# A change to a kernel

A Trainium2 kernel in Tile. Each change is traced through the code before it is run; then its result is given, and at the end why.

## The inputs

The reference program's inputs, by name, type and shape:

~~~text
x: float32 [1250, 512]
src: int32 [40000]
dst: int32 [40000]
edge_attr_4: float32 [40000, 4]
edge_attr_8: float32 [40000, 8]
L0_gnn_W_up0: float32 [128, 128]
L0_gnn_W_up1: float32 [128, 128]
L0_gnn_W_mlp1: float32 [8, 64]
L0_gnn_W_mlp2: float32 [64, 64]
L0_gnn_W_mlp3: float32 [64, 64]
L0_gnn_W_mlp4: float32 [64, 512]
L0_gnn_W_out0: float32 [256, 128]
L0_gnn_W_out1: float32 [256, 128]
L0_ffn_ln_g: float32 [512]
L0_ffn_ln_b: float32 [512]
L0_ffn_wg_group: float32 [512, 4]
L0_ffn_wg_inner: float32 [4, 512, 8]
L0_ffn_W1: float32 [4, 8, 512, 256]
L0_ffn_b1: float32 [4, 8, 256]
L0_ffn_W2: float32 [4, 8, 256, 512]
L0_ffn_b2: float32 [4, 8, 512]
L0_ffn_gln_g: float32 [4, 512]
L0_ffn_gln_b: float32 [4, 512]
L1_gnn_W1: float32 [512, 1024]
L1_gnn_att_src1: float32 [4, 256]
L1_gnn_att_dst1: float32 [4, 256]
L1_gnn_b1: float32 [1024]
L1_gnn_W2: float32 [1024, 1024]
L1_gnn_att_src2: float32 [4, 256]
L1_gnn_att_dst2: float32 [4, 256]
L1_gnn_b2: float32 [1024]
L1_gnn_fcW: float32 [1024, 512]
L1_gnn_fcb: float32 [512]
L1_ffn_gate_weight: float32 [512, 16]
L1_ffn_w1: float32 [16, 512, 512]
L1_ffn_b1: float32 [16, 512]
L1_ffn_w2: float32 [16, 512, 512]
L1_ffn_b2: float32 [16, 512]
~~~

## The kernel

This version passes the check below. Parts that the changes do not touch are left out, as marked.

~~~python
from contextlib import ExitStack
import concourse.bass as bass
import concourse.tile as tile
from concourse import mybir
from concourse.masks import make_identity
from concourse._compat import with_exitstack
F32 = mybir.dt.float32
F16 = mybir.dt.float16
BF16 = mybir.dt.bfloat16
I32 = mybir.dt.int32
AF = mybir.ActivationFunctionType
ALU = mybir.AluOpType
AX = mybir.AxisListType
PSUM = bass.MemoryType.PSUM
DVE = mybir.EngineType.DVE
SP = mybir.EngineType.SP
N = 1250
P = 125
NC = 10
D = 512
KD = D // 128
E = 40000
EJ = E // P
WIN = 32
NW = -(-N // WIN)
GE = 256
GT = GE // 128
NG = E // GE + NW
CG = 128 // WIN
NS = -(-NG // CG)
# ... lines 31 to 38 left out
BC = 2
NB = NC // BC
BN = BC * P
# ... lines 42 to 53 left out
    return bass.AP(tensor=ap.tensor, offset=ap.offset, ap=[[0, rows], [1, n]])
def spread(eng, out, in_):
    n = out.shape[0]
    m = n - n % 16
    for rows in (slice(0, m), slice(m, n)):
        eng.dma_start(out[rows], in_[rows])
# ... lines 60 to 63 left out
        self.ident = const.tile([128, 128], F32, name="ident")
# ... lines 65 to 71 left out
    def transpose(self, out, in_):
        rows = in_.shape[0]
        self.nc.tensor.transpose(out, in_, self.ident[:rows, :rows])
    def ln_stats(self, pool, chunks, n, name):
        nc = self.nc
        mv = pool.tile([P, n, 2], F32, name=f"{name}_mv")
# ... lines 78 to 92 left out
    def rsqrt(self, pool, out, v, name):
        nc = self.nc
        n = v.shape[1]
        r = pool.tile([P, n], F32, name=f"{name}_r", bufs=2)
        nc.scalar.activation(r, v, AF.Ln, bias=self.eps[:P])
        nc.scalar.activation(r, r, AF.Exp, scale=-0.5)
        t = pool.tile([P, n], F32, name=f"{name}_t", bufs=2)
        nc.vector.tensor_tensor(t, r, r, op=ALU.mult)
        nc.vector.scalar_tensor_tensor(t, v, LN_EPS, t, op0=ALU.add, op1=ALU.mult)
        nc.vector.tensor_scalar(t, t, -0.5, 1.5, op0=ALU.mult, op1=ALU.add)
        nc.vector.tensor_tensor(out, r, t, op=ALU.mult)
    def ln_apply(self, dst, src, mv, r, i):
        self.nc.vector.tensor_scalar(dst, src, mv[:, i, 0:1], r[:, i:i + 1],
                                     op0=ALU.subtract, op1=ALU.mult)
def sort_edges(k, src, dst, attr4, attr8, sorted_d, first, then):
# ... lines 108 to 115 left out
    with ExitStack() as es:
        sp = es.enter_context(tc.tile_pool(name="sort", bufs=1, reuse_waits="tile"))
        ps = es.enter_context(tc.tile_pool(name="sort_ps", bufs=1, reuse_waits="tile", space=PSUM))
# ... lines 119 to 140 left out
        nc.gpsimd.iota(near, pattern=[[-2 * WIN, NW]], base=1, channel_multiplier=0,
                       allow_small_or_imprecise_dtypes=True)
# ... lines 143 to 170 left out
        pt = ps.tile([128, NW + 1], F32, name="pt")
        nc.tensor.matmul(pt, ones, tot, start=True, stop=True)
# ... lines 173 to 192 left out
        upto = sp.tile([128, NW], F32, name="upto")
        nc.vector.tensor_tensor_scan(upto, ones_c, ng, 0.0, op0=ALU.mult, op1=ALU.add)
# ... lines 195 to 199 left out
        nc.vector.tensor_scalar(q, q, float(NS0), None, op0=ALU.max)
        si = sp.tile([NS, 1], F32, name="si")
        nc.gpsimd.iota(si, pattern=[[0, 1]], base=0, channel_multiplier=1,
                       allow_small_or_imprecise_dtypes=True)
        ji = sp.tile([NS, CG], F32, name="ji")
        nc.gpsimd.iota(ji, pattern=[[1, CG]], base=0, channel_multiplier=0,
                       allow_small_or_imprecise_dtypes=True)
        pi = sp.tile([128, 1], F32, name="pi")
        nc.gpsimd.iota(pi, pattern=[[0, 1]], base=0, channel_multiplier=1,
                       allow_small_or_imprecise_dtypes=True)
# ... lines 210 to 218 left out
        nc.vector.scalar_tensor_tensor(g, none, float(E), g, op0=ALU.mult, op1=ALU.add)
# ... lines 220 to 222 left out
        for of, to in (("g1", "win1"), ("g", "win")):
# ... lines 224 to 235 left out
        nc.vector.tensor_reduce(gone, part, axis=AX.X, op=ALU.add)
# ... lines 237 to 247 left out
        to = cols[:, 3, :]
        nc.vector.tensor_tensor(to, home, tmp, op=ALU.add)
        nc.vector.tensor_tensor(tmp, on, none, op=ALU.max)
        nc.vector.scalar_tensor_tensor(to, tmp, FAR, to, op0=ALU.mult, op1=ALU.add)
# ... lines 252 to 282 left out
        ident = k.ident[:NS, :NS]
        def columns(t):
            return t[:, :, None].to_broadcast([NS, CG, WIN])
        wide = sp.tile([NS, 6, CG, WIN], F32, name="wide")
        for i, t in enumerate((on, to, back[:, 0, :], back[:, 1, :], back[:, 2, :], held)):
            nc.vector.tensor_copy(wide[:, i], columns(t))
        wide = wide.rearrange("s i j n -> s i (j n)")
# ... lines 290 to 326 left out
            before = sp.tile([P, P], F32, name="before")
            nc.vector.tensor_scalar(before, dif, 0.0, None, op0=ALU.is_gt)
            pre = ps.tile([P, NW], F32, name="pre")
# ... lines 330 to 347 left out
def up_projection(k, es, x, w, xup_d):
    tc, nc = k.tc, k.nc
    up = es.enter_context(tc.tile_pool(name="up", bufs=1, reuse_waits="tile"))
    ps = es.enter_context(tc.tile_pool(name="up_ps", bufs=2, reuse_waits="tile", space=PSUM))
    words = SW - D
    at = (NC - 1) * P // 4 * 4 + 4
# ... lines 354 to 361 left out
        row = diag[:, i, at + i - c * P:][:, :4 * words]
# ... lines 363 to 370 left out
        pt = ps.tile([128, 4, 128], F32, name="pt")
# ... lines 372 to 376 left out
        po = ps.tile([P, 4, 128], F32, name="po")
# ... lines 378 to 382 left out
def edge_sums(k, tables, sorted_d, xup_d, Ws, sums_d, zero, side):
# ... lines 384 to 392 left out
    with ExitStack() as es:
        cp = es.enter_context(tc.tile_pool(name="e_const", bufs=1, reuse_waits="tile"))
        ep = es.enter_context(tc.tile_pool(name="edges", bufs=2, reuse_waits="tile"))
        ps_a = es.enter_context(tc.tile_pool(name="e_psa", bufs=1, reuse_waits="tile", space=PSUM))
        ps_w = es.enter_context(tc.tile_pool(name="e_psw", bufs=2, reuse_waits="tile", space=PSUM))
        ps_m = es.enter_context(tc.tile_pool(name="e_psm", bufs=1, reuse_waits="tile", space=PSUM))
# ... lines 399 to 415 left out
        row = cp.tile([128, WIN], F32, name="row")
        nc.gpsimd.iota(row, pattern=[[1, WIN]], base=0, channel_multiplier=0,
                       allow_small_or_imprecise_dtypes=True)
        pa = ps_a.tile([128, 8, 128], F32, name="pa")
        pc = ps_a.tile([128, 3 * 512], F32, name="pc")
        pab = pa.rearrange("p (a b) d -> p a b d", a=2)
        pays, idxs, rows, hots, nets, made, outs = {}, {}, {}, {}, {}, {}, {}
# ... lines 423 to 430 left out
            idxs[s] = ep.tile([128, TT], I32, name="idx", bufs=3)
# ... lines 432 to 501 left out
        def sums(s, t, lo=-1, hi=3):
            oh = hots[s][1]
            ms = [made[s, t, j // 2][:, j % 2] for j in range(CG)]
            first, last = s == t == 0, t == GT - 1
# ... lines 506 to 536 left out
        def store(s):
            st = nc.gpsimd.indirect_dma_start(
# ... lines 539 to 657 left out
def out_projection(k, pool, ps, w, x, sums_d, c):
# ... lines 659 to 662 left out
    at = pool.tile([128, 8, P], F32, name="at", bufs=2)
    for h in range(2):
        pt = ps.tile([128, 4, 128], F32, name="pt", bufs=3)
# ... lines 666 to 668 left out
    po = ps.tile([P, 4, 128], F32, name="po", bufs=1)
# ... lines 670 to 677 left out
def adjacency(k, pool, ps, n, sums_d, nb_d, adjT_d, b):
# ... lines 679 to 689 left out
    for r in range(0, NC, 2):
        pt = ps.tile([128, 4, 128], F32, name="pt", bufs=n)[:P].rearrange("p (j i) n -> p j i n", j=2)
# ... lines 692 to 699 left out
def grouped_moe(k, x, sums_d, nb_d, adjT_d, finish, zs_d, W_out0, W_out1, ln_g, ln_b, wg_group, wg_inner,
                W1, b1, W2, b2, gln_g, gln_b):
    tc, nc = k.tc, k.nc
    G, EX, H = 4, 8, 256
    GX = G * EX
    HC = H // 128
    SL, TS, NT = MOE_SL, MOE_TS, MOE_NT
    HS = SL // 2
# ... lines 708 to 710 left out
    with ExitStack() as es:
        mp = es.enter_context(tc.tile_pool(name="moe", bufs=1, reuse_waits="tile"))
# ... lines 713 to 728 left out
        wp = sw.enter_context(tc.tile_pool(name="moe_w", bufs=6, reuse_waits="tile"))
# ... lines 730 to 736 left out
        with ExitStack() as s1:
            tc.keep_in_program_order(nc.scalar.preload_act_table_set("natural_log_exp_and_others"))
            tp = s1.enter_context(tc.tile_pool(name="moe_t", bufs=1, reuse_waits="tile"))
            ps = s1.enter_context(tc.tile_pool(name="moe_ps1", bufs=2, reuse_waits="tile", space=PSUM))
            w_out = out_weights(k, tp, W_out0, W_out1)
            wg = tp.tile([128, KD, G + GX], F32, name="wg")
# ... lines 743 to 755 left out
            pb = ps.tile([128, GX * HC + 2 * KD], F32, name="pl")
# ... lines 757 to 761 left out
            pb = ps.tile([P, GX], F32, name="pl")
# ... lines 763 to 770 left out
            nc.gpsimd.iota(dif, pattern=[[1, P]], base=0, channel_multiplier=-1,
                           allow_small_or_imprecise_dtypes=True)
            before = tp.tile([P, P], F32, name="before")
# ... lines 774 to 777 left out
            nc.gpsimd.iota(ti, pattern=[[0, 1]], base=0, channel_multiplier=1,
                           allow_small_or_imprecise_dtypes=True)
            ei = tp.tile([P, GX], F32, name="ei")
            nc.gpsimd.iota(ei, pattern=[[SL, GX]], base=0, channel_multiplier=0,
                           allow_small_or_imprecise_dtypes=True)
            lim = tp.tile([P, GX], F32, name="lim")
            nc.gpsimd.iota(lim, pattern=[[SL, GX]], base=SL, channel_multiplier=0,
                           allow_small_or_imprecise_dtypes=True)
            rev = tp.tile([P, EX], F32, name="rev")
            nc.gpsimd.iota(rev, pattern=[[-1, EX]], base=EX, channel_multiplier=0,
                           allow_small_or_imprecise_dtypes=True)
# ... lines 789 to 812 left out
            for blk in range(NB):
                cs = slice(blk * BC, (blk + 1) * BC)
                mv = tp.tile([P, BC, 2], F32, name="mv", bufs=2)
                for i in range(BC):
                    c = blk * BC + i
                    out_projection(k, tp, ps, w_out, x, sums_d, c)
                    st = tp.tile([P, 6], F32, name="st", bufs=4)
# ... lines 820 to 830 left out
                for i in range(BC):
# ... lines 832 to 837 left out
                    nT = tp.tile([128, KD, P], F32, name="nT", bufs=2)
                    nc.scalar.copy(nT, pn[:, :, :P])
                    pl = ps.tile([P, G + GX], F32, name="pl")
# ... lines 841 to 863 left out
                pr = ps.tile([P, BC * GX], F32, name="pl")
# ... lines 865 to 867 left out
                wide = [P, BC, GX]
# ... lines 869 to 877 left out
                for i in range(BC):
                    for j in range(4):
                        st = nc.gpsimd.indirect_dma_start(
# ... lines 881 to 887 left out
                if blk == 1:
                    pre = [load(e) for e in range(6)]
            pc = ps.tile([P, GX], F32, name="pl")
# ... lines 891 to 900 left out
            upto = tp.tile([P, GX], F32, name="upto")
# ... lines 902 to 911 left out
            pt = ps.tile([1, NT], F32, name="pl")
# ... lines 913 to 915 left out
            wide = [P, NC, GX]
# ... lines 917 to 951 left out
        with ExitStack() as s2:
            sp = s2.enter_context(tc.tile_pool(name="moe_s", bufs=3, reuse_waits="tile"))
            ps_z = s2.enter_context(tc.tile_pool(name="moe_psz", bufs=1, reuse_waits="tile", space=PSUM))
            ps_h = s2.enter_context(tc.tile_pool(name="moe_psh", bufs=2, reuse_waits="tile", space=PSUM))
            ps_o = s2.enter_context(tc.tile_pool(name="moe_pso", bufs=3, reuse_waits="tile", space=PSUM))
            ps_j = s2.enter_context(tc.tile_pool(name="moe_psj", bufs=1, reuse_waits="tile", space=PSUM))
            def rows(e):
# ... lines 959 to 969 left out
            def expert(turned, w1, w2, bias, halves, n, between, store):
# ... lines 971 to 981 left out
                for j in range(halves):
                    po = ps_o.tile([128, D], F32, name="po")
# ... lines 984 to 1004 left out
            with tc.If(some > 0):
                for c in range(NC):
                    for j in range(4):
                        st = nc.gpsimd.indirect_dma_start(
                            out=zs_d, out_offset=bass.IndirectOffsetOnAxis(ap=over_slot[:, c, j:j + 1],
                                                                          axis=0),
# ... lines 1011 to 1020 left out
                    b = sp.tile([128, HC], F32, name="b1")
# ... lines 1022 to 1027 left out
        with ExitStack() as s3:
            cp = s3.enter_context(tc.tile_pool(name="moe_c", bufs=2, reuse_waits="tile"))
            ps = s3.enter_context(tc.tile_pool(name="moe_ps3", bufs=1, reuse_waits="tile", space=PSUM))
            g, x1_d = finish()
            xT = g.xT
            ys, mTs, pms, pgs, ms, stats, xns, pts, phs, arows = {}, {}, {}, {}, {}, {}, {}, {}, {}, {}
# ... lines 1034 to 1040 left out
                pts[c] = ps.tile([128, 4, 128], F32, name="pt", bufs=2)
# ... lines 1042 to 1053 left out
            def gain(c):
                pgs[c] = [ps.tile([P, D], F32, name=f"pg{a}") for a in range(2)]
# ... lines 1056 to 1092 left out
            def gained(c):
                pg = pgs.pop(c)
# ... lines 1095 to 1097 left out
            def final(c):
                st = stats[c + 2]
# ... lines 1100 to 1104 left out
            def normed(c):
                st = stats[c + 2]
# ... lines 1107 to 1110 left out
                pts[-1 - c] = ps.tile([128, 4, 128], F32, name="pt", bufs=2)
# ... lines 1112 to 1127 left out
                stats[t] = cp.tile([P, 3, 4], F32, name="st", bufs=3)
# ... lines 1129 to 1170 left out
class Gat:
    def __init__(self, k, stack, xT, W, watts, a_d):
        tc, nc = k.tc, k.nc
        self.k, self.xT, self.watts, self.a_d, self.layer = k, xT, watts, a_d, 0
        pool = stack.enter_context(tc.tile_pool(name="gat", bufs=1, reuse_waits="tile", side="right"))
        self.wp = stack.enter_context(tc.tile_pool(name="gat_w", bufs=8, reuse_waits="tile", side="right"))
# ... lines 1177 to 1181 left out
    def load_w(self, W):
        kin, cols = W.shape[0] // 128, W.shape[1] // 512
        w = [[self.wp.tile([128, 512], F32, name="w") for _ in range(kin)] for _ in range(cols)]
# ... lines 1185 to 1188 left out
    def terms(self, pool, ps, tag, lo, hi):
        nc, layer = self.k.nc, self.layer
        n, kin = (hi - lo) * P, self.watts[layer].shape[1]
        pa = ps.tile([128, 4, 128], F32, name=tag, bufs=2).rearrange("p a b -> p (a b)")
        cs = slice(lo * P, hi * P)
        for i in range(kin):
            nc.tensor.matmul(pa[:8, :n], self.watts[layer][:, i, :], self.xT[:, i, cs], start=i == 0,
                             stop=i == kin - 1)
        row = pool.tile([8, 4 * P], F32, name="arow", bufs=2)
        nc.scalar.copy(row[:, :n], pa[:8, :n])
        nc.sync.dma_start(self.a_d[:, cs], row[:, :n])
        return row
    def columns(self, row, ps, tag, lo, hi):
        pa = ps.tile([128, 4, 128], F32, name=tag, bufs=2)
        for c in range(hi - lo):
            self.k.transpose(pa[:P, c, :8], row[:, c * P:(c + 1) * P])
        self.k.nc.scalar.copy(self.acol[:, lo:hi, :], pa[:P, :hi - lo, :8])
    def product(self, ps, tag, bufs, kin, half, c):
        ph = ps.tile([P, 512], F32, name=tag, bufs=bufs)
        for i in range(kin):
            self.k.nc.tensor.matmul(ph, self.xT[:, i, c * P:(c + 1) * P], self.w[half][i],
                                    start=i == 0, stop=i == kin - 1)
        return ph
# ... lines 1212 to 1221 stand in the diff
        kin = W.shape[0] // 128
        g.layer = layer
        if layer > 0:
# ... lines 1225 to 1240 stand in the diff
                    nbs[c] = np_.tile([P, N], BF16, name="nb")
                    spread(nc.sync, nbs[c], nb_d[c])
                for hd in range(lo, hi):
                    junk = np_.tile([P, N], BF16, name="junk", bufs=1)
                    nc.vector.tensor_tensor_reduce(junk, rows[hd], nbs[c], 1.0, -BIG, ALU.subtract,
                                                   ALU.max, mx[:, c, hd:hd + 1])
            def terms_rows(blk, rr, lo, hi):
                cs = slice(blk * BC, (blk + 1) * BC)
                n = hi - lo
                ad = acol[:, cs, HEADS + lo:HEADS + hi]
                mm = op.tile([P, BC, HEADS], F32, name="mm", bufs=2)[:, :, :n]
                nc.vector.tensor_tensor(mm, mx[:, cs, lo:hi], ad, op=ALU.add)
                nc.vector.scalar_tensor_tensor(mm, mm, 0.2, mm, op0=ALU.mult, op1=ALU.max)
                col = op.tile([P, HEADS, BC, 2], F32, name="col", bufs=2)
                cv = col[:, :n].rearrange("p h c a -> p c h a")
                nc.vector.tensor_tensor(cv[:, :, :, 0], ad, mm, op=ALU.subtract)
                nc.vector.scalar_tensor_tensor(cv[:, :, :, 1], ad, 0.2, mm, op0=ALU.mult,
                                               op1=ALU.subtract)
                n *= 2 * BC
                pt = ps_f.tile([128, 512], F32, name="pf")
                k.transpose(pt[:n, :P], col.rearrange("p h c a -> p (h c a)")[:, :n])
                rc = op.tile([BC * 8, P], F32, name="rc", bufs=2)
                nc.vector.tensor_copy(rc[:n], pt[:n, :P])
                r = r_d[(blk * HEADS + lo) * 2 * BC:(blk * HEADS + hi) * 2 * BC, :]
                nc.sync.dma_start(r, rc[:n])
                spread(nc.sync, rr[:, lo:hi].rearrange("p h c a n -> p (h c a n)"),
                       r.rearrange("r n -> (r n)")[None, :].to_broadcast([P, n * P]))
# ... lines 1268 to 1272 left out
            def logits(adjb, rr, hd):
                pT = []
                for half in range(2):
# ... lines 1276 to 1284 left out
                    pf = p.rearrange("p i c n -> p (i c n)")
# ... lines 1286 to 1289 left out
            def gathered(pT, hd, ps):
                for p in pT:
                    pf = p.rearrange("p i c n -> p (i c n)")
                    nc.scalar.activation(pf, pf, AF.Exp)
                o = op.tile([P, BC, HID], F32, name="o", bufs=2)
                po = [ps.tile([P, HID + 1], F32, name="po") for _ in range(BC)]
                for half, p in enumerate(pT):
                    for q in range(BC):
                        for i in range(HS):
                            c = half * HS + i
                            nc.tensor.matmul(po[q], p[:, i, q, :], h[:, c, hd, :],
                                             start=c == 0, stop=c == NC - 1)
                for q in range(BC):
                    rs = op.tile([P, 1], F32, name="rs")
                    nc.vector.tensor_scalar(rs, po[q][:, HID:], 1e-16, None, op0=ALU.add)
                    nc.vector.reciprocal(rs, rs)
                    nc.vector.tensor_scalar(o[:, q, :], po[q][:, :HID], rs, None, op0=ALU.mult)
                return o
            def turned(o, blk, hd, ps):
                pt = ps.tile([128, 2, BC, 128], F32, name="pt")
                for j in range(2):
                    for q in range(BC):
                        k.transpose(pt[:, j, q, :P], o[:, q, j * 128:(j + 1) * 128])
                for j in range(2):
                    nc.scalar.activation(
                        xT[:, 2 * hd + j, blk * BN:(blk + 1) * BN]
# ... lines 1316 to 1321 stand in the diff
                    spread(nc.sync, xc, x_d[c * P:(c + 1) * P, :])
                    nc.gpsimd.tensor_tensor(xc, xc, b, op=ALU.add)
                    pf = ps_f.tile([128, 512], F32, name="pf")
                    for i in range(KH):
                        nc.tensor.matmul(pf[:P], xT[:, i, c * P:(c + 1) * P], fw[i],
# ... lines 1327 to 1332 stand in the diff
                br = np_.tile([KH, 128], F32, name="br", bufs=1)
                nc.scalar.dma_start(br, bias.rearrange("(k p) -> k p", p=128))
                if layer > 0:
                    for lo in range(0, NC, 4):
                        hi = min(lo + 4, NC)
                        g.columns(g.terms(np_, ps_f, "pf", lo, hi), ps_f, "pf", lo, hi)
                for hd in range(HEADS):
                    spread((nc.scalar, nc.sync)[hd % 2], rows[hd], g.a_d[hd:hd + 1, :].to_broadcast([P, N]))
                nc.vector.tensor_scalar(ascol, acol[:, :, :HEADS], 0.2, None, op0=ALU.mult)
                pb = ps_f.tile([128, 512], F32, name="pf")
# ... lines 1343 to 1349 left out
                for c in range(BC):
                    maxes(c, 1, HEADS)
                terms_rows(0, ready[1], 1, HEADS)
                for half in range(2):
                    for c in range(0 if layer > 0 else 2 if half == 1 else NC, NC):
                        g.product_kept(g.product(ps_b, "ph", 3, kin, half, c), half, c)
            with ExitStack() as s3:
                ps_o = s3.enter_context(tc.tile_pool(name="gat_pso", bufs=4, reuse_waits="tile", space=PSUM))
                ps_t = s3.enter_context(tc.tile_pool(name="gat_pst", bufs=2, reuse_waits="tile", space=PSUM))
                if layer == 1:
# ... lines 1360 to 1365 stand in the diff
                    pT = ahead
                    if hd < BC and blk + 2 < NB and layer == 0:
                        maxes((blk + 2) * BC + hd, 0, HEADS)
                    if hd == 2 and blk + 1 < NB:
                        soon = block(blk + 1)
                        terms_rows(blk + 1, soon[1], 0, HEADS)
                    if hd == HEADS - 1:
                        ready = soon
                    if i + 1 < len(units):
                        ahead = logits(*ready, units[i + 1][1])
                    o = gathered(pT, hd, ps_o)
                    if before:
                        turned(*before, ps_t)
                        if layer == 1 and before[2] == HEADS - 1:
                            last(before[1])
                    before = o, blk, hd
# ... lines 1382 to 1460 stand in the diff
                nc.vector.max_index(at[:, i:i + 8], top[:, i:i + 8], cur)
                if i + 8 < CAP:
# ... lines 1463 to 1490 stand in the diff
            ps_x = s2.enter_context(tc.tile_pool(name="ec_psx", bufs=1, reuse_waits="tile", space=PSUM))
            ps_h = s2.enter_context(tc.tile_pool(name="ec_psh", bufs=1, reuse_waits="tile", space=PSUM))
            ps_o = s2.enter_context(tc.tile_pool(name="ec_pso", bufs=4, reuse_waits="tile", space=PSUM))
            def gather(e):
                g = gp.tile([HCAP, 2, D], F32, name="g")
                for j in range(2):
                    nc.gpsimd.indirect_dma_start(
                        out=g[:, j, :], out_offset=None, in_=n_d,
                        in_offset=bass.IndirectOffsetOnAxis(ap=idx[:, j, e:e + 1], axis=0))
                return g
            def turned(g):
                px = ps_x.tile([128, KD, 256], F32, name="px")
                for d in range(KD):
                    for j in range(2):
                        k.transpose(px[:, d, j * HCAP:(j + 1) * HCAP],
                                    g[:, j, d * 128:(d + 1) * 128])
# ... lines 1507 to 1518 stand in the diff
                hT = ep.tile([128, KH, CAP], F32, name="hT")
                for i in range(KH):
                    for d in range(KD):
                        nc.tensor.matmul(ph[:, i, :CAP], w1[:, d, i * 128:(i + 1) * 128], xg[:, d, :],
                                         start=d == 0, stop=d == KD - 1)
                for i in range(KH):
                    nc.scalar.activation(hT[:, i, :], ph[:, i, :CAP], AF.Gelu_apprx_tanh,
                                         bias=b1T[:, e * KH + i:e * KH + i + 1])
                if e + 1 < EX:
# ... lines 1528 to 1538 stand in the diff
                        in_=ye[:, j, :], in_offset=None, compute_op=ALU.add)
def top2(k, pool, logits, n, e, rev, hot, less):
    nc = k.nc
    shape = [P, n, e]
    left = pool.tile(shape, F32, name="t_left", bufs=2)
    t = pool.tile(shape, F32, name="t_h", bufs=2)
    best = []
    cur = logits
    for i in range(2):
        m = pool.tile([P, n], F32, name=f"t_m{i}", bufs=2)
        nc.vector.tensor_reduce(m, cur, axis=AX.X, op=ALU.max)
        nc.vector.tensor_tensor(t, cur, m[:, :, None].to_broadcast(shape), op=ALU.is_equal)
        nc.vector.tensor_tensor(t, t, rev[:, None, :].to_broadcast(shape), op=ALU.mult)
        r = pool.tile([P, n], F32, name=f"t_r{i}", bufs=2)
        nc.vector.tensor_reduce(r, t, axis=AX.X, op=ALU.max)
        nc.vector.tensor_tensor(hot[i], t, r[:, :, None].to_broadcast(shape), op=ALU.is_equal)
        if i == 0:
            nc.vector.scalar_tensor_tensor(left, hot[0], -BIG, cur, op0=ALU.mult, op1=ALU.add)
            cur = left
        best.append(m)
    nc.vector.tensor_tensor(less, best[1], best[0], op=ALU.subtract)
def att_products(k, pool, watts, layers):
    nc = k.nc
    HEADS, HID = 4, 256
    att, w = {}, {}
    def step(layer, i, j):
        W, att_src, att_dst, _ = layers[layer]
        if i == j == 0:
            att[layer] = pool.tile([128, 2, HEADS, HID], F32, name="att")
# ... lines 1568 to 1572 left out
        for hd in range(HEADS):
            junk = pool.tile([128, HID], F32, name="attj")
            nc.vector.scalar_tensor_tensor(
                junk, w[0][:, hd, :], 1.0, att[layer][:, j, hd, :], op0=ALU.mult, op1=ALU.mult,
                accum_out=watts[layer][:, i, j * HEADS + hd:j * HEADS + hd + 1])
    return [lambda layer=layer, i=i, j=j: step(layer, i, j) for layer in range(len(layers))
            for i in range(layers[layer][0].shape[0] // 128) for j in range(2)]
@with_exitstack
def kernel_body(
    ctx: ExitStack, tc: tile.TileContext,
# ... lines 1583 to 1585 left out
    gW1, att_src1, att_dst1, gb1, gW2, att_src2, att_dst2, gb2, fcW, fcb,
    gate_weight, ew1, eb1, ew2, eb2,
    out,
):
    nc = tc.nc
    const = ctx.enter_context(tc.tile_pool(name="const", bufs=1, reuse_waits="tile"))
    dram = ctx.enter_context(tc.tile_pool(name="dram", bufs=1, space=bass.MemoryType.DRAM))
    k = Ctx(tc, const)
    sorted_d = dram.tile([E + GE, PW], F32, name="sorted_d")
    xup_d = dram.tile([N, SW], F32, name="xup_d")
    sums_d = dram.tile([CARRY + 256, SUMS], F32, name="sums_d")
    nb_d = dram.tile([NC, P, N], BF16, name="nb_d")
    adjT_d = dram.tile([NB, P, NC, BN], F32, name="adjT_d")
    x1_d = dram.tile([N, D], F32, name="x1_d")
# ... lines 1600 to 1605 stand in the diff
    with ExitStack() as turned:
        with tc.tile_pool(name="xres", bufs=1, reuse_waits="tile") as xp:
            x = xp.tile([P, NC, D], F32, name="x")
            w_up = xp.tile([128, 2, 128], F32, name="w_up")
            k.keep = const
            def first():
                for c in range(0, NC, 2):
                    spread((nc.scalar, nc.sync)[c // 2 % 2], x[:, c:c + 2, :],
                           rearr_nodes(x_in)[:, c:c + 2, :])
                nc.sync.dma_start(w_up[:, 0, :], W_up0)
                nc.sync.dma_start(w_up[:, 1, :], W_up1)
            tables = sort_edges(k, src, dst, edge_attr_4, edge_attr_8, sorted_d, first,
                                lambda es: up_projection(k, es, x, w_up, xup_d))
            with tc.tile_pool(name="keep", bufs=1, reuse_waits="tile") as keep:
                zero = keep.tile([128, N], F32, name="zero")
                nc.gpsimd.memset(zero, 0.0)
                steps = att_products(k, keep, watts, layers)
# ... lines 1623 to 1625 left out
                    if 4 <= s < 4 + len(steps):
                        steps[s - 4]()
                edge_sums(k, tables, sorted_d, xup_d, (W_mlp1, W_mlp2, W_mlp3, W_mlp4), sums_d, zero,
                          side)
            def finish():
                xT = turned.enter_context(
                    tc.tile_pool(name="xT", bufs=1, reuse_waits="tile", side="right")).tile(
                    [128, 2 * KD, N], F32, name="xT")
                k.gat = Gat(k, turned, xT, gW1, watts, a_d)
# ... lines 1635 to 1642 stand in the diff
    'L0_gnn_W_mlp4', 'L0_gnn_W_out0', 'L0_gnn_W_out1',
    'L0_ffn_ln_g', 'L0_ffn_ln_b', 'L0_ffn_wg_group', 'L0_ffn_wg_inner', 'L0_ffn_W1', 'L0_ffn_b1',
    'L0_ffn_W2', 'L0_ffn_b2', 'L0_ffn_gln_g', 'L0_ffn_gln_b',
    'L1_gnn_W1', 'L1_gnn_att_src1', 'L1_gnn_att_dst1', 'L1_gnn_b1', 'L1_gnn_W2',
    'L1_gnn_att_src2', 'L1_gnn_att_dst2', 'L1_gnn_b2', 'L1_gnn_fcW', 'L1_gnn_fcb',
    'L1_ffn_gate_weight', 'L1_ffn_w1', 'L1_ffn_b1', 'L1_ffn_w2', 'L1_ffn_b2',
]
def kernel(**inputs):
    import numpy as np
# ... lines 1652 to 1655 left out
    for name in _INS:
        a = np.ascontiguousarray(inputs[name])
        arrays[f"in_{name}"] = a
        args.append(nc.dram_tensor(f"in_{name}", a.shape, mybir.dt.from_np(a.dtype),
                                   kind="ExternalInput").ap())
    args.append(nc.dram_tensor("out_x", (N, D), F32, kind="ExternalOutput").ap())
# ... lines 1662 to 1664 left out
~~~

## The check

Each version is built for the chip and then run in the instruction-level simulator with its race detector on. The run must end, and the outputs must be finite and agree with the reference within bounds. A version can fail by a data race, a semaphore race, a deadlock, NaN or inf, wrong values, a read of memory that it has not written, or a refusal by the build. The simulator fills memory that was never written with NaN and refuses most reads of bytes that still belong to an earlier tile. Tile gives a tile its slot at its first write; tiles of one tag take their slots in the order in which the code first writes them, while other ready work may be reordered; a deadlock over slots is found when the kernel is built.

## Change 1, to the kernel above

~~~diff
--- before.py
+++ after.py
@@ -1212,10 +1212,10 @@
     def product_kept(self, ph, half, c):
         self.k.nc.scalar.copy(self.h[:, c, 2 * half:2 * half + 2, 0:256],
                               ph.rearrange("p (a b) -> p a b", a=2))
-def gat(g, x_d, xo_d, nb_d, adjT_d, r_d, layers, fcW, fcb):
+def gat(g, x_d, xo_d, nb_d, adjT_d, r_d, layers, fcW, fcb, gate_weight, n_d, aff_d):
     k, xT, h, mx, acol = g.k, g.xT, g.h, g.mx, g.acol
     tc, nc = k.tc, k.nc
-    HEADS, HID = 4, 256
+    HEADS, HID, EX = 4, 256, 16
     KH = HEADS * HID // 128
     HS = NC // 2
     for layer, (W, _, _, bias) in enumerate(layers):
@@ -1225,16 +1225,17 @@
             g.w = g.load_w(W)
         with ExitStack() as sl:
             lp = sl.enter_context(tc.tile_pool(name="gat_l", bufs=1, reuse_waits="tile"))
-            rows = [lp.tile([P, N], F32, name=f"row{hd}") for hd in range(HEADS)]
             bT = lp.tile([128, KH], F32, name="bT")
             ascol = lp.tile([P, NC, HEADS], F32, name="ascol")
             if layer == 1:
                 b = lp.tile([P, D], F32, name="fcb")
                 spread(nc.scalar, b, bcast_rows(fcb, P))
-            np_ = sl.enter_context(tc.tile_pool(name="gat_nb", bufs=2, reuse_waits="tile"))
             bp = sl.enter_context(tc.tile_pool(name="gat_b", bufs=2, reuse_waits="tile"))
             ep = sl.enter_context(tc.tile_pool(name="gat_e", bufs=4, reuse_waits="tile"))
             op = sl.enter_context(tc.tile_pool(name="gat_o", bufs=4, reuse_waits="tile"))
+            rs = sl.enter_context(ExitStack())
+            np_ = rs.enter_context(tc.tile_pool(name="gat_nb", bufs=2, reuse_waits="tile"))
+            rows = [np_.tile([P, N], F32, name=f"row{hd}", bufs=1) for hd in range(HEADS)]
             nbs = {}
             def maxes(c, lo, hi):
                 if lo == 0:
@@ -1316,6 +1317,8 @@
                         .rearrange("p (q n) -> p q n", n=P), pt[:, j, :, :P], AF.Relu,
                         bias=bT[:, 2 * hd + j:2 * hd + j + 1])
             def last(blk):
+                mv = hp.tile([P, BC, 2], F32, name="mv")
+                xs = []
                 for q in range(BC):
                     c = blk * BC + q
                     xc = op.tile([P, D], F32, name="xc", bufs=2)
@@ -1327,6 +1330,44 @@
                                          start=i == 0, stop=i == KH - 1)
                     nc.vector.tensor_tensor(xc, pf[:P], xc, op=ALU.add)
                     spread(nc.sync, xo_d[c * P:(c + 1) * P, :], xc)
+                    st = hp.tile([P, 6], F32, name="st")
+                    nc.vector.bn_stats(st, xc)
+                    nc.vector.bn_aggr(mv[:, q, :], st)
+                    xs.append(xc)
+                r = hp.tile([P, BC], F32, name="r")
+                k.rsqrt(hp, r, mv[:, :, 1], "rf")
+                aff = hp.tile([P, BC, EX], F32, name="aff")
+                for q in range(BC):
+                    c = blk * BC + q
+                    n = hp.tile([P, D], F32, name="n")
+                    k.ln_apply(n, xs[q], mv, r, q)
+                    spread(nc.scalar, n_d[c * P:(c + 1) * P, :], n)
+                    pt = ps_f.tile([128, 512], F32, name="pf").rearrange("p (d n) -> p d n", d=KD)
+                    for d in range(KD):
+                        k.transpose(pt[:, d, :P], n[:, d * 128:(d + 1) * 128])
+                    nT = hp.tile([128, KD, P], F32, name="nT")
+                    nc.scalar.copy(nT, pt[:, :, :P])
+                    pl = ps_f.tile([128, 512], F32, name="pf")[:P, :EX]
+                    for d in range(KD):
+                        nc.tensor.matmul(pl, nT[:, d, :], wg[:, d, :], start=d == 0, stop=d == KD - 1)
+                    nc.vector.tensor_copy(aff[:, q, :], pl)
+                m = hp.tile([P, BC], F32, name="m")
+                wide = [P, BC, EX]
+                nc.vector.tensor_reduce(m, aff, axis=AX.X, op=ALU.max)
+                nc.vector.tensor_tensor(aff, aff, m[:, :, None].to_broadcast(wide), op=ALU.subtract)
+                nc.scalar.activation(aff, aff, AF.Exp)
+                nc.vector.tensor_reduce(m, aff, axis=AX.X, op=ALU.add)
+                nc.vector.reciprocal(m, m)
+                nc.vector.tensor_tensor(aff, aff, m[:, :, None].to_broadcast(wide), op=ALU.mult)
+                pa = ps_f.tile([128, 512], F32, name="pf").rearrange("p (q n) -> p q n", q=4)
+                for q in range(BC):
+                    k.transpose(pa[:EX, q, :P], aff[:, q, :])
+                at = hp.tile([EX, BC, P], F32, name="at")
+                nc.scalar.copy(at, pa[:EX, :BC, :P])
+                for q in range(BC):
+                    c = blk * BC + q
+                    o = c % HS * P
+                    nc.sync.dma_start(aff_d[c // HS * EX:(c // HS + 1) * EX, o:o + P], at[:, q, :])
             ps_f = sl.enter_context(tc.tile_pool(name="gat_psf", bufs=2, reuse_waits="tile", space=PSUM))
             with ExitStack() as s1:
                 ps_b = s1.enter_context(tc.tile_pool(name="gat_psb", bufs=3, reuse_waits="tile", space=PSUM))
@@ -1360,6 +1401,11 @@
                     fw = g.load_w(fcW)[0]
                 for c in range(BC, NC if layer == 1 else 2 * BC):
                     maxes(c, 0, HEADS)
+                if layer == 1:
+                    rs.close()
+                    hp = sl.enter_context(tc.tile_pool(name="gat_h", bufs=2, reuse_waits="tile"))
+                    wg = hp.tile([128, KD, EX], F32, name="wg", bufs=1)
+                    nc.scalar.dma_start(wg, gate_weight.rearrange("(k p) e -> p k e", p=128))
                 units = [(blk, hd) for blk in range(NB) for hd in range(HEADS)]
                 before = None
                 for i, (blk, hd) in enumerate(units):
@@ -1382,79 +1428,57 @@
                 turned(*before, ps_t)
                 if layer == 1:
                     last(NB - 1)
-def expert_choice(k, x_d, out, gate_weight, W1, b1, W2, b2):
+def expert_choice(k, n_d, aff_d, out, W1, b1, W2, b2):
     tc, nc = k.tc, k.nc
     EX, H = 16, 512
     CAP = N // EX * 2
     HCAP = CAP // 2
     KH = H // 128
     CAP8 = (CAP + 7) // 8 * 8
+    HN = N // 2
+    ROWS = 32 + EX
     with ExitStack() as es:
         mp = es.enter_context(tc.tile_pool(name="ec", bufs=1, reuse_waits="tile"))
-        wp = es.enter_context(tc.tile_pool(name="ec_w", bufs=4, reuse_waits="tile"))
-        dp = es.enter_context(tc.tile_pool(name="ec_d", bufs=1, space=bass.MemoryType.DRAM))
-        n_d = dp.tile([N, D], F32, name="n_d")
+        wp = es.enter_context(tc.tile_pool(name="ec_w", bufs=7, reuse_waits="tile"))
         def load_expert(e):
             w1 = wp.tile([128, KD, H], F32, name="w1")
             nc.sync.dma_start(w1, W1[e].rearrange("(k p) h -> p k h", p=128))
             w2 = wp.tile([128, KH, D], F32, name="w2")
             nc.sync.dma_start(w2, W2[e].rearrange("(k p) d -> p k d", p=128))
             return w1, w2
-        wg = mp.tile([128, KD, EX], F32, name="wg")
-        nc.scalar.dma_start(wg, gate_weight.rearrange("(k p) e -> p k e", p=128))
+        affT = mp.tile([ROWS, HN], F32, name="affT")
+        nc.vector.memset(affT, 0.0)
+        for h in range(2):
+            nc.sync.dma_start(affT[32 * h:32 * h + EX, :], aff_d[h * EX:(h + 1) * EX, :])
         b1r = mp.tile([EX * KH, 128], F32, name="b1r")
         nc.scalar.dma_start(b1r, b1.rearrange("e (k p) -> (e k) p", p=128))
-        b2r = mp.tile([EX, D], F32, name="b2r")
-        nc.scalar.dma_start(b2r, b2)
+        b2r = mp.tile([ROWS, D], F32, name="b2r")
+        for h in range(2):
+            nc.scalar.dma_start(b2r[32 * h:32 * h + EX, :], b2)
         x = mp.tile([P, NC, D], F32, name="x")
         b1T = mp.tile([128, EX * KH], F32, name="b1T")
-        aff = mp.tile([P, NC, EX], F32, name="aff")
-        affT = mp.tile([EX, N], F32, name="affT")
         gate = mp.tile([HCAP, 2, EX], F32, name="gate")
         idx = mp.tile([HCAP, 2, EX], I32, name="idx")
+        both = mp.tile([HCAP, 2, 2, ROWS], F32, name="both")
+        nc.gpsimd.memset(both, 0.0)
+        iot = mp.tile([ROWS, HN], F32, name="iot")
+        nc.gpsimd.memset(iot, 0.0)
+        for h in range(2):
+            nc.gpsimd.iota(iot[32 * h:32 * h + EX], pattern=[[1, HN]], base=h * HN, channel_multiplier=0,
+                           allow_small_or_imprecise_dtypes=True)
+        taken = mp.tile([ROWS, HN], F32, name="taken")
         pre = []
         with tc.tile_pool(name="ec_t", bufs=1, reuse_waits="tile") as tp, \
-                tc.tile_pool(name="ec_ps1", bufs=2, reuse_waits="tile", space=PSUM) as ps:
+                tc.tile_pool(name="ec_ps1", bufs=1, reuse_waits="tile", space=PSUM) as ps:
             pb = ps.tile([128, EX * KH], F32, name="pb", bufs=1)
             k.transpose(pb, b1r)
             nc.vector.tensor_copy(b1T, pb)
+            pre += [load_expert(e) for e in range(7)]
             for c in range(NC):
-                spread(nc.sync, x[:, c, :], x_d[c * P:(c + 1) * P, :])
-            pre += [load_expert(0), load_expert(1), load_expert(2)]
-            mv = tp.tile([P, NC, 2], F32, name="mv")
-            for c in range(NC):
-                st = tp.tile([P, 6], F32, name="st", bufs=4)
-                nc.vector.bn_stats(st, x[:, c, :])
-                nc.vector.bn_aggr(mv[:, c, :], st)
-            r = tp.tile([P, NC], F32, name="r")
-            k.rsqrt(tp, r, mv[:, :, 1], "rf")
-            for c in range(NC):
-                n = tp.tile([P, D], F32, name="n", bufs=3)
-                k.ln_apply(n, x[:, c, :], mv, r, c)
-                spread(nc.scalar, n_d[c * P:(c + 1) * P, :], n)
-                pt = ps.tile([128, KD, 128], F32, name="pt")
-                for d in range(KD):
-                    k.transpose(pt[:, d, :P], n[:, d * 128:(d + 1) * 128])
-                nT = tp.tile([128, KD, P], F32, name="nT", bufs=2)
-                nc.scalar.copy(nT, pt[:, :, :P])
-                pl = ps.tile([P, EX], F32, name="pl")
-                for d in range(KD):
-                    nc.tensor.matmul(pl, nT[:, d, :], wg[:, d, :], start=d == 0, stop=d == KD - 1)
-                nc.vector.tensor_copy(aff[:, c, :], pl)
-            m = tp.tile([P, NC], F32, name="m")
-            nc.vector.tensor_reduce(m, aff, axis=AX.X, op=ALU.max)
-            nc.vector.tensor_tensor(aff, aff, m[:, :, None].to_broadcast([P, NC, EX]), op=ALU.subtract)
-            nc.scalar.activation(aff, aff, AF.Exp)
-            nc.vector.tensor_reduce(m, aff, axis=AX.X, op=ALU.add)
-            nc.vector.reciprocal(m, m)
-            nc.vector.tensor_tensor(aff, aff, m[:, :, None].to_broadcast([P, NC, EX]), op=ALU.mult)
-            for c in range(NC):
-                pa = ps.tile([EX, 128], F32, name="pl")
-                k.transpose(pa[:, :P], aff[:, c, :])
-                nc.scalar.copy(affT[:, c * P:(c + 1) * P], pa[:, :P])
-            left = tp.tile([EX, N], F32, name="left")
-            top = tp.tile([EX, CAP8], F32, name="top")
-            at = tp.tile([EX, CAP8], mybir.dt.uint32, name="at")
+                spread(nc.sync, x[:, c, :], out[c * P:(c + 1) * P, :])
+            left = tp.tile([ROWS, HN], F32, name="left")
+            top = tp.tile([ROWS, CAP8], F32, name="top")
+            at = tp.tile([ROWS, CAP8], mybir.dt.uint32, name="at")
             cur = affT
             for i in range(0, CAP, 8):
                 nc.vector.max(top[:, i:i + 8], cur)
@@ -1463,28 +1487,28 @@
                     nc.vector.match_replace(out=left, in_to_replace=top[:, i:i + 8], in_values=cur,
                                             imm_value=-1.0)
                     cur = left
-                else:
-                    last = tp.tile([EX, 8], F32, name="last")
-                    nc.vector.tensor_copy(last, top[:, i:i + 8])
-                    nc.vector.memset(last[:, CAP - i:], -1.0)
-                    nc.vector.match_replace(out=left, in_to_replace=last, in_values=cur,
-                                            imm_value=-1.0)
-            atf = tp.tile([EX, CAP8], F32, name="atf")
-            nc.vector.tensor_copy(atf, at)
-            for j in range(2):
-                pg = ps.tile([HCAP, EX], F32, name="pl")
-                k.transpose(pg, atf[:, j * HCAP:(j + 1) * HCAP])
-                nc.vector.tensor_copy(idx[:, j, :], pg)
-                pg = ps.tile([HCAP, EX], F32, name="pl")
-                k.transpose(pg, top[:, j * HCAP:(j + 1) * HCAP])
-                nc.vector.tensor_copy(gate[:, j, :], pg)
-            taken = tp.tile([EX, N], F32, name="taken")
-            nc.vector.scalar_tensor_tensor(taken, left, 0.0, affT, op0=ALU.is_lt, op1=ALU.mult)
-            for c in range(NC):
-                po = ps.tile([P, D], F32, name="pt")
-                nc.tensor.matmul(po, taken[:, c * P:(c + 1) * P], b2r, start=True, stop=True)
-                nc.vector.tensor_tensor(x[:, c, :], po, x[:, c, :], op=ALU.add)
-                spread(nc.sync, out[c * P:(c + 1) * P, :], x[:, c, :])
+            lists = tp.tile([ROWS, 2, CAP], F32, name="lists")
+            nc.vector.tensor_copy(lists[:EX, 0, :], top[:EX, :CAP])
+            nc.vector.tensor_copy(lists[:EX, 1, :], at[:EX, :CAP])
+            nc.vector.tensor_copy(lists[32:, 0, :], top[32:, CAP - 1::-1])
+            nc.vector.tensor_scalar(lists[32:, 1, :], at[32:, CAP - 1::-1], float(HN), None, op0=ALU.add)
+            pgs = [ps.tile([HCAP, 2, 2, EX], F32, name=f"pg{h}") for h in range(2)]
+            for v in range(2):
+                for h in range(2):
+                    for j in range(2):
+                        q = slice(32 * h, 32 * h + EX)
+                        nc.tensor.transpose(pgs[h][:, v, j, :], lists[q, v, j * HCAP:(j + 1) * HCAP],
+                                            k.ident[q, q])
+            pair = tp.tile([HCAP, 2, 2, 2, EX], F32, name="pair")
+            for h in range(2):
+                nc.vector.tensor_copy(pair[:, :, h], pgs[h])
+            first = tp.tile([HCAP, 2, EX], F32, name="first")
+            nc.vector.tensor_tensor(first, pair[:, 0, 0], pair[:, 0, 1], op=ALU.is_ge)
+            nc.vector.tensor_tensor(pair[:, 1, 0], pair[:, 1, 0], pair[:, 1, 1], op=ALU.subtract)
+            nc.vector.tensor_tensor(pair[:, 1, 0], pair[:, 1, 0], first, op=ALU.mult)
+            nc.vector.tensor_tensor(both[:, 1, :, :EX], pair[:, 1, 0], pair[:, 1, 1], op=ALU.add)
+            nc.vector.tensor_copy(idx, both[:, 1, :, :EX])
+            nc.vector.tensor_tensor(gate, pair[:, 0, 0], pair[:, 0, 1], op=ALU.max)
         with ExitStack() as s2:
             ep = s2.enter_context(tc.tile_pool(name="ec_e", bufs=2, reuse_waits="tile"))
             gp = s2.enter_context(tc.tile_pool(name="ec_g", bufs=3, reuse_waits="tile"))
@@ -1507,12 +1531,38 @@
                 xg = ep.tile([128, KD, CAP], F32, name="xg")
                 nc.vector.tensor_copy(xg, px[:, :, :CAP])
                 return xg
+            def second_biases():
+                nc.vector.tensor_copy(both[:, 0, :, :EX], gate)
+                nc.vector.tensor_copy(both[:, :, :, 32:], both[:, :, :, :EX])
+                rows = ep.tile([ROWS, 2, CAP], F32, name="rows", bufs=1)
+                for v in range(2):
+                    pt = ps_o.tile([128, D], F32, name="po")
+                    for j in range(2):
+                        k.transpose(pt[:ROWS, j * HCAP:(j + 1) * HCAP], both[:, v, j, :])
+                    nc.vector.tensor_copy(rows[:, v, :], pt[:ROWS, :CAP])
+                least = ep.tile([ROWS, 1], F32, name="least", bufs=1)
+                nc.vector.tensor_reduce(least, rows[:, 0, :], axis=AX.X, op=ALU.min)
+                nc.vector.scalar_tensor_tensor(rows[:, 1, :], rows[:, 0, :], least, rows[:, 1, :],
+                                               op0=ALU.is_equal, op1=ALU.mult)
+                upto = ep.tile([ROWS, 1], F32, name="upto", bufs=1)
+                nc.vector.tensor_reduce(upto, rows[:, 1, :], axis=AX.X, op=ALU.max)
+                nc.vector.tensor_scalar(taken, iot, upto, None, op0=ALU.is_le)
+                nc.vector.scalar_tensor_tensor(taken, affT, least, taken, op0=ALU.is_equal, op1=ALU.mult)
+                nc.vector.scalar_tensor_tensor(taken, affT, least, taken, op0=ALU.is_gt, op1=ALU.add)
+                nc.vector.tensor_tensor(taken, taken, affT, op=ALU.mult)
+                for c in range(NC):
+                    q, o = 32 * (c // (NC // 2)), c % (NC // 2) * P
+                    po = ps_o.tile([128, D], F32, name="po")
+                    nc.tensor.matmul(po[:P], taken[q:q + EX, o:o + P], b2r[q:q + EX, :], start=True,
+                                     stop=True)
+                    nc.vector.tensor_tensor(x[:, c, :], po[:P], x[:, c, :], op=ALU.add)
+                    spread(nc.scalar, out[c * P:(c + 1) * P, :], x[:, c, :])
             gs = [gather(0), gather(1)]
             xg = turned(gs.pop(0))
             for e in range(EX):
                 w1, w2 = pre.pop(0)
-                if e + 3 < EX:
-                    pre.append(load_expert(e + 3))
+                if e + 7 < EX:
+                    pre.append(load_expert(e + 7))
                 if e + 2 < EX:
                     gs.append(gather(e + 2))
                 ph = ps_h.tile([128, KH, 256], F32, name="ph")
@@ -1528,11 +1578,13 @@
                     xg = turned(gs.pop(0))
                 ye = gp.tile([HCAP, 2, D], F32, name="ye")
                 for j in range(2):
-                    py = ps_o.tile([P, D], F32, name="po")
+                    py = ps_o.tile([128, D], F32, name="po")
                     for i in range(KH):
                         nc.tensor.matmul(py[:HCAP], hT[:, i, j * HCAP:(j + 1) * HCAP], w2[:, i, :],
                                          start=i == 0, stop=i == KH - 1)
                     nc.scalar.activation(ye[:, j, :], py[:HCAP], AF.Copy, scale=gate[:, j, e:e + 1])
+                if e == 0:
+                    second_biases()
                 for j in range(2):
                     nc.gpsimd.indirect_dma_start(
                         out=out, out_offset=bass.IndirectOffsetOnAxis(ap=idx[:, j, e:e + 1], axis=0),
@@ -1600,6 +1652,8 @@
     a_d = dram.tile([8, N], F32, name="a_d")
     r_d = dram.tile([NC * 8, P], F32, name="r_d")
     zs_d = dram.tile([MOE_ROWS, D], F32, name="zs_d")
+    n_d = dram.tile([N, D], F32, name="n_d")
+    aff_d = dram.tile([32, N // 2], F32, name="aff_d")
     layers = (gW1, att_src1, att_dst1, gb1), (gW2, att_src2, att_dst2, gb2)
     watts = [const.tile([128, W.shape[0] // 128, 8], F32, name=f"watt{i}")
              for i, (W, _, _, _) in enumerate(layers)]
@@ -1635,8 +1689,8 @@
                 return k.gat, x1_d
             grouped_moe(k, x, sums_d, nb_d, adjT_d, finish, zs_d, W_out0, W_out1, ln_g, ln_b, wg_group, wg_inner, fW1, fb1, fW2, fb2,
                         gln_g, gln_b)
-        gat(k.gat, x1_d, out, nb_d, adjT_d, r_d, layers, fcW, fcb)
-    expert_choice(k, out, out, gate_weight, ew1, eb1, ew2, eb2)
+        gat(k.gat, x1_d, out, nb_d, adjT_d, r_d, layers, fcW, fcb, gate_weight, n_d, aff_d)
+    expert_choice(k, n_d, aff_d, out, ew1, eb1, ew2, eb2)
 _INS = [
     'x', 'src', 'dst', 'edge_attr_4', 'edge_attr_8',
     'L0_gnn_W_up0', 'L0_gnn_W_up1', 'L0_gnn_W_mlp1', 'L0_gnn_W_mlp2', 'L0_gnn_W_mlp3',
~~~

### Trace

1. Hunks in order.
- `gat` gains `gate_weight`, `n_d`, `aff_d`, `EX = 16`.
- `rows` moves from `lp` into `np_`, which now opens last, under its own stack `rs`.
- `last` gains LayerNorm, gate matmul and softmax: pool `hp`, tag `pf` of `ps_f`, writes to `n_d` and `aff_d`.
- Layer 1: `rs.close()`, `hp` ("gat_h") opens, `wg` loads.
- `expert_choice`: `wp` bufs 7, two-half tiles with ROWS = 48, HN = 625; top-k per half, merge through `pgs`, `pair`.
- `second_biases` added, called at e == 0; prefetch distance 7; `py` becomes [128, D].
- `kernel_body`: DRAM tiles `n_d` [1250, 512], `aff_d` [32, 625].

2. Is anything from `np_` used after `rs.close()`? In layer 1, `for c in range(BC, NC ...): maxes(c, 0, HEADS)` ends before the close, and the loop's `maxes` call is guarded by `layer == 0`. `br` and `g.terms(np_, ...)` come earlier. No printed line touches `rows` or `nbs` later. Order of pools: `np_` closes while `ps_f`, `ps_o`, `ps_t` are open, but those are PSUM; among this layer's SBUF pools `np_` is the newest. `hp` enters `sl` while `s3` is open and closes after it, again in another memory. How the allocator treats this is not printed.

3. SBUF in `gat`, layer 1. Freed by the close: rows 4 × 5000, nb 2 × 2500, junk 2500, arow 2 × 2000, br 512, about 32,000 B. `hp`: n 2 × 2048, nT 2 × 2000, at 2 × 1000, wg 256, small tiles below 1 KiB, about 11 KiB. It fits in what was freed.

4. Slots in `last`. `xc` has bufs=2 and `xs` holds BC = 2 tiles, both read by `ln_apply` within the same call, so no third is needed before they are released. `pf` (2 slots) is taken in the order pf(q0), pf(q1), pt, pl, pt, pl, pa; each is read (add, `nT` copy, `aff` copy, `at` copy) by a line that precedes the allocation two places later. `terms_rows` takes and drains its `pf` outside `last`. No cycle. `pt[:, d, :P]` gets 125 columns and `nT` copies `pt[:, :, :P]` only. `pa[:EX, :BC, :P]` matches the two transposes. PSUM banks do not grow.

5. `aff_d` indices, HS = 5. c = 0: rows 0:16, columns 0:125. c = 4: columns 500:625. c = 5 (blk 2, q 1): rows 16:32, columns 0:125. c = 9: rows 16:32, columns 500:625. `last` runs for blocks 0 to 3 in the loop and block 4 afterwards, so all 32 × 625 values are written. Node c·125 + p of half 1 has local index node − 625, which `+ float(HN)` and `base=h * HN` restore. `aff_d` and `n_d` are DRAM pool tiles, so Tile orders the later reads behind these stores.

6. SBUF in `expert_choice`, bytes per partition. `wp`: w1 and w2 8192 each, × 7 = 114,688. `mp`: x 20,480; affT, iot, taken 7500; b2r 2048; b1r 512; b1T 256; gate, idx 256; both 768; sum 31,820. `ep`: xg 4992, hT 4992, rows 1248, about 11,300. `gp`: g and ye 3 × 4096 each, 24,576. Total about 182,400 against about 208 KiB = 212,992. Not all `const` tiles are printed; about 30 KB remain for them. Loads 0 to 6 fill seven slots; load 7, written in trip e = 0, needs expert 0's slot. It sits on the sync queue, and expert 0's matmuls need nothing later on that queue.

7. PSUM. First scope: pb, pg0, pg1, one bank each (256 B). Transposes read `lists` at partitions 0 and 32, two row tiles; the Trainium skill, PSUM — Partial Sum Buffer, states that different row tiles must not write one bank together. `pgs[h]` gives each half its own bank, and `k.ident[q, q]` starts on the same partition as its input. In `second_biases`, c = 4 (q = 0) and c = 5 (q = 32) write separate `po` tiles. Second scope: px 2, ph 2, po 4 banks, and all `po` are now [128, 512]. Two `py` are drained before `second_biases` takes more.

8. Unwritten rows 16:32. `affT` is memset to 0, `iot` and `both` too. `max` runs on zeros there; `match_replace` writes all 48 rows of `left`. `lists` rows 16:32 stay unwritten and are never read (q is 0:16 or 32:48). `b2r` rows 16:32 are never read. In `rows`, columns 16:32 of `both` are zero, so `least` = 0, `upto` = 0, `taken` is finite. `both[:, :, :, 32:]` is 16 wide, equal to `:EX`.

9. Reversed slice. CAP = 78 × 2 = 156, CAP8 = 160. Trips i = 0 to 152 fill `top[:, 0:160]`; i = 152 has 160 < 156 false, so no replace, and the removed `last` block fed only the old `taken`. `top[32:, 155::-1]` yields elements 155 down to 0, 156 wide like `lists[32:, 0, :]`. The Trainium skill, VectorE: DVE Perf Modes, allows step −1; whether the slicing accepts it is not printed.

10. Merge values. A descending, B ascending, both 156 long from 625 candidates each. Position i compares A[i] with the (155 − i)-th largest of half 1; the elementwise maximum is exactly the top 156 of the union. `pair` is [p, v, h, j, e]; `pair[:, :, h]` matches `pgs[h]` [p, v, j, e]. idx = (iA − iB)·first + iB, exact in fp32 for values up to 1249. `is_ge` prefers half 0, the lower node index. Indices within one expert are unique, as the scatter needs.

11. `taken`. `least` is the smallest gate chosen; `upto` the largest chosen index with that gate. taken = (aff == least)·(iot ≤ upto) + (aff > least), times aff. This reproduces the chosen set, given that transposes carry fp32 values unchanged. `least` and `affT` start on partition 0 alike. Matmul c = 7: q = 32, o = 250, nodes 875 to 999; lhsT and rhs both start at 32.

12. Order on `out`. `x` loads from `out` after `gat` stored it. The loads feed the adds in `second_biases`, whose plain stores must land before the first accumulating scatter; the Trainium skill, DMA: Bandwidth & Descriptors, warns that an accumulate beside another write loses data. `if e == 0: second_biases()` stands before the scatter loop, so Tile records store then scatter on `out` and places the waits. The gathers read `n_d`, not `out`.

13. Weighing. No step reached a certain fault. Open risks: the build refusing the negative slice, the pool close order or SBUF space, then a race report. The riskiest new access is the plain store to `out` in the expert loop, closed by the call at e == 0 ahead of the scatters. The version should pass.

Verdict before the run: it passes the check (chance of passing: 66 in 100).

### Result

The version passed the check. It also gave the right result on a Trainium2 chip.

## Why change 1 passed

A near version read memory that it had not written, or went out of bounds:

~~~text
RuntimeError: Attempt to read data for sbuf tensor iot_20031 (id: 2763) accessed memory that's potentially conflicting with
  - adjb_16947 (line 1271, id: 2351)
  - adjb_19034 (line 1271, id: 2635)
  - adjb_19412 (line 1271, id: 2683)
~~~

From that version to this one:

~~~diff
--- before.py
+++ after.py
@@ -1463,4 +1463,5 @@
         nc.gpsimd.memset(both, 0.0)
         iot = mp.tile([ROWS, HN], F32, name="iot")
+        nc.gpsimd.memset(iot, 0.0)
         for h in range(2):
             nc.gpsimd.iota(iot[32 * h:32 * h + EX], pattern=[[1, HN]], base=h * HN, channel_multiplier=0,
~~~

The split into two halves puts experts on partitions 0:16 and 32:48 of tiles with ROWS = 48, leaving a gap at 16:32. `iot` is where the near version broke. The two `nc.gpsimd.iota(iot[32 * h:32 * h + EX], ...)` calls write only 0:16 and 32:48, while `nc.vector.tensor_scalar(taken, iot, upto, None, op0=ALU.is_le)` in `second_biases` reads all 48 partitions.

The deciding rule is the check's: the simulator refuses most reads of bytes that still belong to an earlier tile. `nc.gpsimd.memset(iot, 0.0)` writes the 16 gap partitions under the name `iot` before that read.

The near version lacks that line. Its message names `iot_20031` as the tensor read and three `adjb` tiles, from `gat`, as the owners of the bytes. It does not name the instruction; the `is_le` line is the only printed read of `iot`, so it is likely the one.

`affT` has the same gap, `both` has it in columns 16:32 of its last axis, and each has its own memset; `lists` and `b2r` are read only at 0:16 and 32:48. The matmul takes `taken[q:q + EX, ...]`, so gap rows never reach `out`; no run of the near version on a chip is shown. This version was right on a chip.

The trace in hindsight. Step 8 decided it: "`affT` is memset to 0, `iot` and `both` too" names the line the near version lacks. Step 13 ranked the store to `out` as riskiest and left the gap rows out of its ranking.



Step 2 rested on left-out lines for later uses of `np_` and on the allocator; step 6 on unprinted `const` tiles; step 9 on the slicing of `CAP - 1::-1`; step 12 on Tile ordering the accesses to `out`. The pass settles the negative slice, the pool close order and the SBUF space for the build, and the race detector reported nothing on `out`.

To carry over. When a change places data on partitions 0:16 and 32:48 of one tile, list every instruction that reads the whole tile and check that a memset or full write covers the gap partitions under that tile's name first.
